# A change to a kernel

A Trainium2 kernel in raw Bass. Each change is traced through the code before it is run; then its result is given, and at the end why.

## The inputs

The reference program's inputs, by name, type and shape:

~~~text
x: float32 [4, 256, 256]
ctx_2048: float32 [4, 64, 256]
mask_BxS2_ik0: int32 [4, 64]
mask_Bx1xSxS2_ff0: float32 [4, 1, 256, 64]
mask_BxS2_bf1: bool [4, 64]
L0_xattn_q_w: float32 [256, 256]
L0_xattn_q_b: float32 [256]
L0_xattn_kv_w: float32 [256, 512]
L0_xattn_kv_b: float32 [512]
L0_xattn_out_w: float32 [256, 256]
L0_xattn_out_b: float32 [256]
L0_xattn_postnorm_w: float32 [256]
L0_xattn_mlp_w1: float32 [256, 1024]
L0_xattn_mlp_b1: float32 [1024]
L0_xattn_mlp_w2: float32 [1024, 256]
L0_xattn_mlp_b2: float32 [256]
L1_xattn_Wq: float32 [256, 256]
L1_xattn_bq: float32 [256]
L1_xattn_Wk: float32 [256, 64]
L1_xattn_bk: float32 [64]
L1_xattn_Wv: float32 [256, 64]
L1_xattn_bv: float32 [64]
L1_xattn_Wo: float32 [256, 256]
L1_xattn_bo: float32 [256]
L1_xattn_gamma: float32 [256]
L1_xattn_beta: float32 [256]
L2_xattn_ln1_scale: float32 [256]
L2_xattn_ln1_offset: float32 [256]
L2_xattn_wq1: float32 [256, 2048]
L2_xattn_bq1: float32 [2048]
L2_xattn_wk1: float32 [256, 2048]
L2_xattn_bk1: float32 [2048]
L2_xattn_wv1: float32 [256, 2048]
L2_xattn_bv1: float32 [2048]
L2_xattn_wo1: float32 [2048, 256]
L2_xattn_bo1: float32 [256]
L2_xattn_bias_k1: float32 [1, 1, 16, 128]
L2_xattn_bias_v1: float32 [1, 1, 16, 128]
L2_xattn_ln2_scale: float32 [256]
L2_xattn_ln2_offset: float32 [256]
L2_xattn_wq2: float32 [256, 2048]
L2_xattn_bq2: float32 [2048]
L2_xattn_wk2: float32 [256, 2048]
L2_xattn_bk2: float32 [2048]
L2_xattn_wv2: float32 [256, 2048]
L2_xattn_bv2: float32 [2048]
L2_xattn_wo2: float32 [2048, 256]
L2_xattn_bo2: float32 [256]
L2_xattn_bias_k2: float32 [1, 1, 16, 128]
L2_xattn_bias_v2: float32 [1, 1, 16, 128]
L2_xattn_ln_mlp_scale: float32 [256]
L2_xattn_ln_mlp_offset: float32 [256]
L2_xattn_w_fc1: float32 [256, 1024]
L2_xattn_b_fc1: float32 [1024]
L2_xattn_w_fc2: float32 [1024, 256]
L2_xattn_b_fc2: float32 [256]
L3_xattn_ln1_w: float32 [256]
L3_xattn_ln1_b: float32 [256]
L3_xattn_q_w: float32 [256, 256]
L3_xattn_q_b: float32 [256]
L3_xattn_k_w: float32 [256, 256]
L3_xattn_k_b: float32 [256]
L3_xattn_v_w: float32 [256, 256]
L3_xattn_v_b: float32 [256]
L3_xattn_cproj_w: float32 [256, 256]
L3_xattn_cproj_b: float32 [256]
L3_xattn_ln2_w: float32 [256]
L3_xattn_ln2_b: float32 [256]
L3_xattn_fc_w: float32 [256, 1024]
L3_xattn_fc_b: float32 [1024]
L3_xattn_proj_w: float32 [1024, 256]
L3_xattn_proj_b: float32 [256]
~~~

## The kernel

This version passes the check below. Parts that the changes do not touch are left out, as marked.

~~~python
from contextlib import ExitStack
import concourse.bass as bass
from concourse import mybir
P = 128
B, S, D, T = 4, 256, 256, 64
NQ = B * S // P
NC = D // P
F = 4 * D
NF = F // P
H0 = 16
H2, DH2 = 16, 128
NK2 = B * T + 1
# ... lines 13 to 19 left out
GROUP = 4
DIRECT = 4
# ... lines 22 to 28 stand in the diff
ACT = mybir.ActivationFunctionType
AX = mybir.AxisListType.X
# ... lines 31 to 45 left out
ROWS = ["L0_out_b", "L0_mlp_b2", "L1_bo", "L1_gamma", "L1_beta", "L2_bo1", "L2_bo2", "L2_b_fc2",
        "L3_cproj_b", "L3_proj_b"]
def column_table():
    at, n = {}, 0
# ... lines 50 to 52 left out
        at[name] = (n, k)
# ... lines 54 to 57 left out
        self.filled, self.drained = filled, drained
# ... lines 59 to 61 left out
        self.tiles = {}
    def take(self, key, drains=1, among=(0, 1, 2)):
        s = next(x for x in self.order if x in among)
        before = self.owed[s]
# ... lines 66 to 69 left out
        self.tiles[key] = (s, self.uses[s], self.owed[s])
        return s, before
    def slot(self, key):
        return self.tiles[key][0]
    def full(self, key):
        s, n, _ = self.tiles[key]
        return self.filled[s], n
    def empty(self, key):
        s, _, n = self.tiles[key]
        return self.drained[s], n
def build(nc, t, out):
    ctx = ExitStack()
    with ctx:
        def sb(name, shape, dt=F32):
            return ctx.enter_context(nc.sbuf_tensor(name, shape, dt))
        def sem(name):
            return ctx.enter_context(nc.semaphore(name))
        wide_ps = ctx.enter_context(nc.psum_tensor("wide_ps", [P, 3, 1024], F32))
        narrow_ps = ctx.enter_context(nc.psum_tensor("narrow_ps", [P, 2, 512], F32))
        wide = Ring([sem(f"wide{i}_filled") for i in range(3)], [sem(f"wide{i}_drained") for i in range(3)])
        narrow = Ring([sem(f"narrow{i}_filled") for i in range(2)], [sem(f"narrow{i}_drained") for i in range(2)])
# ... lines 91 to 97 left out
        rows = sb("rows", [P, len(ROWS), D])
        mask1 = sb("mask1", [P, NQ, T])
        mask3 = sb("mask3", [P, B, T])
        xB = sb("xB", [P, NQ, D])
        xn = sb("xn", [P, NQ, D])
        ctxT = sb("ctxT", [P, NC, B * T])
        ctxD = sb("ctxD", [P, NC, B, 2, T])
# ... lines 105 to 118 left out
        wkrep = sb("wkrep", [P, NC, NC, P])
        bvhot = sb("bvhot", [P, H2, 32])
        vwb = sb("vwb", [P, D])
        HEAD = 528
        headbuf = sb("headbuf", [P, 2 * HEAD])
        kT2 = headbuf[:, 0:NC * B * T].rearrange("p (c n) -> p c n", c=NC)
        with ExitStack() as twins:
            def twin(name, shape):
                return twins.enter_context(nc.sbuf_tensor(name, shape, F32R))
            xq_r = twin("xq_r", [P, 4112])
            actT_r = twin("actT_r", [P, NC, B * S])
            wstream_r = twin("wstream_r", [P, 8192])
# ... lines 131 to 143 stand in the diff
        mask0i = probs[32:33, 0, 0:B * T].bitcast(I32)
        mask3i = headbuf[:, 640:640 + B * T // 4].bitcast(U8)
        xparts = [xq_r[:, 0:2048].rearrange("p (c n) -> p c n", c=NC), actT_r]
        with ExitStack() as first:
            def sb0(name, shape, dt=F32R):
                return first.enter_context(nc.sbuf_tensor(name, shape, dt))
# ... lines 150 to 156 left out
            vctx0 = [vpad_mem[:, 1024 + 256 * b:1280 + 256 * b] for b in range(B)]
            keysum = sb0("keysum0", [P, 4, 2, S], F32)
# ... lines 159 to 165 stand in the diff
        ctx_exp = [wsmall[:, i * 512:(i + 1) * 512] for i in range(4)]
        qscratch = nc.dram_tensor("qscratch", (GROUPS0, QK_ROWS, 8, S), F32).ap()
        kscratch = nc.dram_tensor("kscratch", (GROUPS0, QK_ROWS, 8, KEYS0), F32).ap()
        w0 = wstream
# ... lines 170 to 191 stand in the diff
        out_w1 = wsmall[:, 768:1280].rearrange("p (c n) -> p c n", c=NC)
        vpad1 = region[:, 0:2048].rearrange("p (b r n) -> p b r n", b=B, r=16)
# ... lines 194 to 199 left out
        def kv_weights(a, h):
            g, o = 4 * a + h // GROUP, h % GROUP * P
            at = [w[:, g % 2 * 4096 + 1024:g % 2 * 4096 + 3072].rearrange("p (m c n) -> p m c n", m=2, c=NC)[:, :, :, o:o + P]
                  for w in (wstream, wstream_r)]
            high = probs_r[:, h % 2, 0:512].rearrange("p (m c n) -> p m c n", m=2, c=NC)
            return at[0], high, at[1]
        w3 = [wsmall[:, i * 512:(i + 1) * 512].rearrange("p (c n) -> p c n", c=NC) for i in range(4)]
# ... lines 207 to 213 stand in the diff
        link_pool = sem("pool_step")
# ... lines 215 to 225 left out
        xn_ready = sem("xn_ready")
        x2_ready = sem("x2_ready")
        x_split = sem("mlp_input_split")
        w_high = sem("mlp_weights_high")
        w_split = sem("mlp_weights_split")
        hidden_split = sem("hidden_split")
# ... lines 232 to 239 left out
        prob_ready = sem("probs_normalized")
# ... lines 241 to 247 left out
        def column(name, i=0):
            r = colrow[name][0] + i
            return col[:, r // P, r % P:r % P + 1]
# ... lines 251 to 256 left out
        base = {}
        probcount = [0]
        shiftcount = [0]
        at = 0
# ... lines 261 to 332 left out
        def done3(step):
            return step - 3 if 0 <= step - 3 < NQ else None
        qoff = lambda q: slice(q * P, (q + 1) * P)
# ... lines 336 to 343 left out
        def _(pe):
            mm = nc.tensor.matmul
            def take_wide(key, drains=1, among=(0, 1, 2)):
                s, before = wide.take(key, drains, among)
                if before:
                    pe.wait_ge(wide.drained[s], before)
                return wide_ps[:, s, :], wide.filled[s]
            def take_narrow(key, drains=1, among=(0, 1)):
                s, before = narrow.take(key, drains, among)
                if before:
                    pe.wait_ge(narrow.drained[s], before)
                return narrow_ps[:, s, :], narrow.filled[s]
            def turn(key, src, ready=None, drains=1, halves=(0, 1), among=(0, 1, 2)):
                for half in halves:
                    ps, filled = take_wide((key, half), drains, among)
                    for j in range(4):
# ... lines 360 to 362 left out
                        for c in range(NC):
                            m = nc.tensor.transpose(ps[:, c * 512 + j * P:c * 512 + (j + 1) * P],
                                                    src[:, q, c * P:(c + 1) * P], ident[:])
# ... lines 366 to 439 stand in the diff
                m.then_inc(filled, 1)
# ... lines 441 to 447 left out
            def keys_small(layer, wk):
                ps, filled = take_wide(("k", layer), 2)
                for c in range(NC):
                    for kc in range(NC):
                        m = mm(ps[:, c * 256:(c + 1) * 256], wk(kc, c), ctxT[:, kc, :], start=kc == 0, stop=kc == NC - 1)
                m.then_inc(filled, 1)
# ... lines 454 to 525 left out
                tiles = [take_quarter(("S", step, i)) for i in range(2)]
# ... lines 527 to 603 left out
            for s in range(2):
                pe.wait_ge(quarter.drained[s], quarter.owed[s])
            pe.wait_ge(load["cols"], 16)
            def small_keys1():
                pe.wait_ge(wk_ready, 2)
                keys_small(1, lambda kc, c: wkrep[:, kc, c, :])
# ... lines 610 to 619 stand in the diff
                ps, filled = take_wide(("S", base["1"] + i), among=SCORES)
# ... lines 621 to 720 left out
            def attend2(a):
# ... lines 722 to 724 left out
                for step in range(-3, NQ + 1):
# ... lines 726 to 736 left out
                    if step >= 1:
# ... lines 738 to 748 left out
                        mm(ps[:, 0:D], probsbT[:, u % 2, :], vwb[:, :], start=False, stop=True).then_inc(filled, 1)
# ... lines 750 to 754 left out
            attend2(1)
# ... lines 756 to 774 stand in the diff
                pe.wait_ge(*wide.empty(("T", u)))
                if q == 0:
                    pe.wait_ge(*wide.empty(("v", 3)))
                for c in range(NC):
                    for j in range(4):
# ... lines 780 to 797 stand in the diff
                return dst, src.rearrange("(c p) n -> p c n", p=P)
# ... lines 799 to 802 left out
            sp.dma_start(*halves(q_w0, t["L0_xattn_q_w"])).then_inc(load["q_w0"], 16)
# ... lines 804 to 854 left out
            for g in range(8):
# ... lines 856 to 869 left out
                if g == 3:
                    sp.wait_ge(*narrow.full(("proj", 1, NQ - 1)))
                    for w, key in zip(w3, ("q_w", "k_w", "v_w", "cproj_w")):
                        sp.dma_start(*halves(w, t["L3_xattn_" + key])).then_inc(load["w3"], 16)
# ... lines 874 to 882 stand in the diff
            sp.wait_ge(stored, 16 * NQ)
        @block.scalar
        def _(act):
            act.dma_start(mask0i, t["mask_BxS2_ik0"].rearrange("(a b) k -> a (b k)", a=1)).then_inc(load["mask0"], 16)
            act.dma_start(ctxT[:], t["ctxT"].rearrange("(c p) n -> p c n", p=P)).then_inc(load["ctxT"], 16)
            act.dma_start(col[:].rearrange("p a n -> p (a n)"), t["cols"]).then_inc(load["cols"], 16)
            def evac(dst, src, ring, key, **kw):
                nc.scalar.activation(dst, src, ACT.Identity, **kw).then_inc(ring.drained[ring.slot(key)], 1)
            def turned(key, dst):
# ... lines 892 to 895 left out
            def norm_turned(k, w, b, halves=(0, 1)):
                for half in halves:
                    key = (("ln", k), half)
                    act.wait_ge(*wide.full(key))
                    for c in range(NC):
                        kw = {"scale": column(w, c)}
                        if b:
# ... lines 903 to 935 stand in the diff
                act.wait_ge(*wide.full(key))
                evac(probsT[:, u % 2, :], wide_ps[:, wide.slot(key), :], wide, key)
# ... lines 938 to 994 left out
            def keys_small(layer, kb):
                key = ("k", layer)
                act.wait_ge(*wide.full(key))
                for c in range(NC):
                    evac(kT2[:, c, :], wide_ps[:, wide.slot(key), c * 256:(c + 1) * 256], wide, key, bias=column(kb, c))
# ... lines 1000 to 1008 left out
            for step in range(STEPS0):
                exp0(step)
                for job in side0(step):
                    side0_copy(job)
# ... lines 1013 to 1021 stand in the diff
                    attended(1, *units1[step - 2], "L1_bv")
# ... lines 1023 to 1034 left out
            def weights_high(a, h):
# ... lines 1036 to 1038 left out
                loaded, high, _ = kv_weights(a, h)
# ... lines 1040 to 1061 left out
            def attend2(a):
                u0 = base["2a" if a == 0 else "2b"]
                for step in range(-2, NQ):
# ... lines 1065 to 1068 left out
                    if a == 1 and 2 <= step < 6:
                        if step == 2:
                            act.wait_ge(load["mlp2"], 32)
                            act.wait_ge(*wide.full(("VW", 1, 7)))
                        mlp_high(nc.scalar.copy, 1, step - 2).then_inc(w_high, 1)
            precompute2(0)
            attend2(0)
            precompute2(1)
# ... lines 1077 to 1102 stand in the diff
            chain = [0]
            def link(ins):
                chain[0] += 1
                ins.then_inc(link_dve, 1)
                dve.wait_ge(link_dve, chain[0])
            def stat(k, q):
                src, eps = NORMS[k]
# ... lines 1110 to 1115 left out
            def norm(k, q):
                src, _ = NORMS[k]
# ... lines 1118 to 1124 left out
            NORMS = [(xB, 1e-6), (xA, 1e-6), (xB, 1e-5), (xB, 1e-5), (xB, 1e-5), (xB, 1e-5), (xB, 1e-5)]
# ... lines 1126 to 1133 left out
            def add_residual(key, dst, q, n):
                dve.wait_ge(*narrow.full(key))
                dve.wait_ge(row_added, n * NQ + q + 1)
                v.tensor_tensor(dst[:, q, :], narrow_ps[:, narrow.slot(key), 0:D], dst[:, q, :], ALU.add
                                ).then_inc(narrow.drained[narrow.slot(key)], 1)
            def weights_low(n, chunk):
                dve.wait_ge(w_high, 4 * n + chunk + 1)
                mlp_low(v, n, chunk).then_inc(w_split, 1)
            def x_parts(n, half, ready):
                for key in ready:
                    dve.wait_ge(*key)
                cols = slice(half * 512, (half + 1) * 512)
                v.tensor_copy(xparts[0][:, :, cols], actT[:, :, cols]).then_inc(x_split, 1)
# ... lines 1147 to 1168 stand in the diff
                key = ("S", u)
                dve.wait_ge(*wide.full(key))
                if u >= 2:
                    dve.wait_ge(prob_ready, probcount[u - 2])
# ... lines 1173 to 1184 left out
            def middle(u, n_scores):
                dve.wait_ge(exp_done, shiftcount[u + 1])
                s3 = scoresb[:, u % 3, 0:16 * n_scores].rearrange("p (h k) -> p h k", h=16)
                first = DIRECT if n_scores == T else 0
                link(v.tensor_reduce(sums[:, u % 3, first:], s3[:, first:], AX, ALU.add))
                v.reciprocal(rcp[:, u % 3, :], sums[:, u % 3, :]).then_inc(rcp_ready, 1)
# ... lines 1191 to 1266 left out
            for step in (STEPS0 - 2, STEPS0 - 1):
                for i in range(2):
                    dve.wait_ge(*quarter.empty(("S", step, i)))
                dve.wait_ge(*narrow.full(("ao", 0, *group0(GROUPS0 - 2))))
# ... lines 1271 to 1273 left out
            def last_projections0(fp):
                if fp < 2:
# ... lines 1276 to 1282 stand in the diff
                dve.wait_ge(kv_high, a * H2 + h + 1)
                loaded, high, low = kv_weights(a, h)
                for m in range(2):
                    ins = v.tensor_tensor(low[:, m], loaded[:, m], high[:, m].bitcast(F32), ALU.subtract)
# ... lines 1287 to 1383 left out
            for b in range(B):
                for i in range(2):
                    dst = diagonal(region, 12288 + b * 256 + 16 * i, [(P, NC), (32, 4), (1, 16)])
# ... lines 1387 to 1406 stand in the diff
            chain = [0]
            def link(ins):
                chain[0] += 1
                ins.then_inc(link_pool, 1)
                pool.wait_ge(link_pool, chain[0])
# ... lines 1412 to 1417 left out
            def add_row(q, dst, src, name):
                g.tensor_tensor(dst[:, q, :], src[:, q, :], row(name), ALU.add).then_inc(row_added, 1)
            def rstd_of(k, q):
                pool.wait_ge(stat_ready, k * NQ + q + 1)
                g.tensor_tensor(rstd[:, q:q + 1], veps[:, q:q + 1], mhalf[:], ALU.pow).then_inc(rstd_ready, 1)
            def stream_norm(k, q, before, name):
                if q is not None:
                    rstd_of(k, q)
                if before is not None and name:
                    pool.wait_ge(xn_ready, k * NQ + before + 1)
                    add_row(before, xB, xB, name)
            def shift(u, n_scores):
                pool.wait_ge(max_ready, u + 1)
                s3 = scoresb[:, u % 3, 0:16 * n_scores].rearrange("p (h k) -> p h k", h=16)
                first = DIRECT if n_scores == T else 0
                g.tensor_tensor(s3[:, first:], s3[:, first:],
                                mx[:, u % 3, first:].unsqueeze(2).broadcast_to([P, 16 - first, n_scores]), ALU.subtract
                                ).then_inc(shifted, 1)
# ... lines 1436 to 1506 left out
            def attend(first, n, n_scores, k, done, name):
                for step in range(-2, n + 4):
                    if 0 <= step < n:
                        normalize(first + step, n_scores)
                    if step + 2 < n:
                        shift(first + step + 2, n_scores)
                    stream_norm(k, done(step), done(step - 1), name)
            attend(base["1"], len(units1), T, 1, done1, None)
            for q in range(NQ):
                pool.wait_ge(xn_ready, NQ + q + 1)
                link(g.tensor_tensor(xn[:, q, :], xn[:, q, :], row("L1_gamma"), ALU.mult))
                g.tensor_tensor(xB[:, q, :], xn[:, q, :], row("L1_beta"), ALU.add).then_inc(x2_ready, 1)
# ... lines 1519 to 1521 left out
            attend(base["2b"], NQ, 65, 4, done2, "L2_b_fc2")
# ... lines 1523 to 1536 stand in the diff
    values["xT"], values["ctxT"] = tokens.T, context.T
# ... lines 1538 to 1548 left out
    cols = np.zeros((P, 3 * P), np.float32)
    for name, (at, k) in column_table().items():
# ... lines 1551 to 1565 left out
~~~

## The check

Each version is built for the chip and then run in the instruction-level simulator with its race detector on. The run must end, and the outputs must be finite and agree with the reference within bounds. A version can fail by a data race, a semaphore race, a deadlock, NaN or inf, wrong values, a read of memory that it has not written, or a refusal by the build. The simulator fills memory that was never written with NaN and refuses most reads of bytes that still belong to an earlier tile. The race detector takes semaphore waits and drains, with what follows from them, as order. Queue order serves between TensorE's matmuls and transposes, except in the row-tile case below; on another engine it does not order a compute instruction's write after an earlier compute instruction's read, whatever the distance. It also counts as data races, when nothing orders them, two engines on one PSUM bank and 32-partition quadrant, reads included; two matmuls from different row tiles of one tiling mode into one bank and quadrant; and two Pool instructions in which different Q7 cores both read or both write the same 16 partitions, the cores being counted from each operand's start partition. A wait on an engine's compute instruction covers its earlier compute instructions. Most reads of SBUF or PSUM bytes last written under another tensor's name are refused, padding included.

## Change 1, to the kernel above

~~~diff
--- before.py
+++ after.py
@@ -22,7 +22,8 @@
 TURN_AT = ((10, 14), (4, 6))
 NEG0 = -(2.0 ** 100)
 NEG3 = -3.4028234663852886e38
-TURN_UP = (2, 1, 1)
+TURN_UP = (2, 1)
+W1X = 13312
 SCORES, TURNS = (0, 1), (2,)
 ATTENDED, SIDE = (0,), (1,)
 ALU = mybir.AluOpType
@@ -131,13 +132,17 @@
             scoresb_r = twin("scoresb_r", [P, 3, 16 * 65])
             probs_r = twin("probs_r", [P, 2, 1024])
             hidden = twin("hidden", [P, 2, NF, 512])
+            twin("behind_hidden", [P, W1X - 2 * NF * 512])
+            w1x_r = twin("w1x_r", [P, 4096])
         xq = sb("xq", [P, 4112])
         xA = xq[:, 2064:4112].rearrange("p (q d) -> p q d", q=NQ)
         qT = xq[:, 0:2048].rearrange("p (c n) -> p c n", c=NC)
+        qT3 = xq[:, 2064:4112].rearrange("p (c n) -> p c n", c=NC)
         actT = sb("actT", [P, NC, B * S])
         wstream = sb("wstream", [P, 8192])
         scoresb = sb("scoresb", [P, 3, 16 * 65])
         probs = sb("probs", [P, 2, 1024])
+        gelu = sb("gelu", [P, 3, 1024])
         scoresflat = scoresb[:].rearrange("p a n -> p (a n)")
         heads = [headbuf[:, 0:HEAD], headbuf[:, HEAD:2 * HEAD],
                  scoresflat[:, 1024:1024 + HEAD], scoresflat[:, 1024 + HEAD:1024 + 2 * HEAD]]
@@ -159,7 +164,7 @@
             denominv = sb0("denominv0", [P, S], F32)
             ones0 = sb0("ones0", [P, 3, 32], F32)
             vbias0 = sb0("vbias0", [P, D], F32)
-        region = sb("region", [P, 16416])
+        region = sb("region", [P, W1X + 4096])
         maskrow0 = maxrow[32:33, 0, :].bitcast(F32)
         pair_exp = ([scoresb[:, i, 0:1024] for i in range(3)] + [probs[:, i, :] for i in range(2)]
                     + [probsT[:, i, :] for i in range(2)])
@@ -170,22 +175,22 @@
         q_w0 = w0[:, 0:512].rearrange("p (c n) -> p c n", c=NC)
         kv_w0 = w0[:, 512:1536].rearrange("p (c two n) -> p c two n", c=NC, two=2)
         out_w0 = w0[:, 1536:2048].rearrange("p (c n) -> p c n", c=NC)
-        MLP_LOW = [(2048, 4096), (0, 2048), (0, 2048)]
-        MLP_HIGH = [(6144, 0), (4096, 6144), (4096, 6144)]
+        MLP_AT = [[(2048, 6144), (4096, 0)], [(0, 4096), (2048, 6144)], [(0, 2048), (0, 4096)]]
+        def mlp_area(n, which):
+            low, high = MLP_AT[n][which]
+            if (n, which) == (2, 0):
+                return region[:, W1X + low:W1X + low + 2048], w1x_r[:, high:high + 2048], w1x_r[:, low:low + 2048]
+            return wstream[:, low:low + 2048], wstream_r[:, high:high + 2048], wstream_r[:, low:low + 2048]
         def mlp_load(n, which):
-            return wstream[:, MLP_LOW[n][which]:MLP_LOW[n][which] + 2048].rearrange("p (c n) -> p c n", c=(NC, NF)[which])
+            return mlp_area(n, which)[0].rearrange("p (c n) -> p c n", c=(NC, NF)[which])
         def mlp_parts(n, which):
-            return [wstream_r[:, at[n][which]:at[n][which] + 2048].rearrange("p (c n) -> p c n", c=(NC, NF)[which])
-                    for at in (MLP_HIGH, MLP_LOW)]
+            return [part.rearrange("p (c n) -> p c n", c=(NC, NF)[which]) for part in mlp_area(n, which)[1:]]
         def mlp_high(copy, n, chunk):
-            which, o = chunk // 2, chunk % 2 * 1024
-            high, low = MLP_HIGH[n][which] + o, MLP_LOW[n][which] + o
-            return copy(wstream_r[:, high:high + 1024], wstream[:, low:low + 1024])
+            raw, high, _ = (part[:, chunk % 2 * 1024:chunk % 2 * 1024 + 1024] for part in mlp_area(n, chunk // 2))
+            return copy(high, raw)
         def mlp_low(engine, n, chunk):
-            which, o = chunk // 2, chunk % 2 * 1024
-            high, low = MLP_HIGH[n][which] + o, MLP_LOW[n][which] + o
-            return engine.tensor_tensor(wstream_r[:, low:low + 1024], wstream[:, low:low + 1024],
-                                        wstream_r[:, high:high + 1024].bitcast(F32), ALU.subtract)
+            raw, high, low = (part[:, chunk % 2 * 1024:chunk % 2 * 1024 + 1024] for part in mlp_area(n, chunk // 2))
+            return engine.tensor_tensor(low, raw, high.bitcast(F32), ALU.subtract)
         q_w1 = wsmall[:, 0:512].rearrange("p (c n) -> p c n", c=NC)
         k_w1 = wsmall[:, 512:640].rearrange("p (c n) -> p c n", c=NC)
         v_w1 = wsmall[:, 640:768].rearrange("p (c n) -> p c n", c=NC)
@@ -207,7 +212,7 @@
         kbd3 = region[:, 8192:12288].rearrange("p (c b h k) -> p c b h k", c=NC, b=B, h=8)
         vpad3 = region[:, 12288:13312].rearrange("p (b r n) -> p b r n", b=B, r=8)
         load = {k: sem("loaded_" + k) for k in
-                ("x", "xT0", "xT1", "ctxT", "ctxD", "cols", "rows", "xTrest", "mask0", "masks", "v_b0", "q_w0", "k_w0", "v_w0", "out_w0", "mlp0", "w1", "w3", "mlp2", "mlp3")}
+                ("x", "xT0", "xT1", "ctxT", "ctxD", "cols", "rows", "xTrest", "mask0", "masks", "v_b0", "q_w0", "k_w0", "v_w0", "out_w0", "mlp0", "w1", "w3", "mlp2", "mlp3_up", "mlp3_down")}
         ring_loaded = [sem("ring0_loaded"), sem("ring1_loaded")]
         consts = sem("consts_ready")
         link_dve = sem("dve_step")
@@ -366,74 +371,82 @@
                     m.then_inc(filled, 1)
             def norm_turn(k, halves=(0, 1), among=(0, 1, 2)):
                 turn(("ln", k), xn, lambda q: pe.wait_ge(xn_ready, k * NQ + q + 1), 2, halves, among)
-            def queries(layer, w, src_key):
+            def queries1(w, src_key):
                 for c in range(NC):
-                    ps, filled = take_wide(("q", layer, c))
+                    ps, filled = take_wide(("q", 1, c))
                     for half in range(2):
                         pe.wait_ge(*wide.empty((src_key, half)))
                         for kc in range(NC):
                             m = mm(ps[:, half * 512:(half + 1) * 512], w[:, kc, c * P:(c + 1) * P],
                                    actT[:, kc, half * 512:(half + 1) * 512], start=kc == 0, stop=kc == NC - 1)
                     m.then_inc(filled, 1)
+            def queries3(half):
+                ps, filled = take_wide(("q", 3, half), 2)
+                pe.wait_ge(*wide.empty((("ln", 5), half)))
+                for c in range(NC):
+                    for kc in range(NC):
+                        m = mm(ps[:, c * 512:(c + 1) * 512], w3[0][:, kc, c * P:(c + 1) * P],
+                               actT[:, kc, half * 512:(half + 1) * 512], start=kc == 0, stop=kc == NC - 1)
+                m.then_inc(filled, 1)
             PARTS = ((0, 0), (1, 0), (0, 1))
-            def mlp(n, k, between=None, late=None):
-                w1, w2 = mlp_parts(n, 0), mlp_parts(n, 1)
-                def up(half, fp):
-                    ps, filled = take_wide(("up", n, half, fp), 2)
-                    pe.wait_ge(x_split, 2 * (2 * n + half) + 1)
-                    if half == 0 and fp == 0:
-                        pe.wait_ge(w_split, 4 * n + 2)
-                    for j in range(2):
-                        f = 2 * fp + j
-                        for kc in range(NC):
-                            for i, (pw, px) in enumerate(PARTS):
-                                if fp == 0 and j == 0 and kc == 0 and px == 1:
-                                    pe.wait_ge(x_split, 2 * (2 * n + half) + 2)
-                                m = mm(ps[:, j * 512:(j + 1) * 512], w1[pw][:, kc, f * P:(f + 1) * P],
-                                       xparts[px][:, kc, half * 512:(half + 1) * 512],
-                                       start=kc == 0 and i == 0, stop=kc == NC - 1 and i == 2)
-                    m.then_inc(filled, 1)
-                def down(q):
-                    tiles = []
-                    if q == 0:
-                        pe.wait_ge(w_split, 4 * n + 4)
-                    for fs in (range(NF - 2), range(NF - 2, NF)):
-                        for i in range(2):
-                            if 0 in fs:
-                                tiles.append(take_narrow(("down", n, q + i)))
-                            ps, filled = tiles[i]
-                            for f in fs:
-                                if q % 4 == 0 and f % 2 == 0 and i == 0:
-                                    pe.wait_ge(hidden_split, 8 * n + 4 * (q // 4) + f // 2 + 1)
-                                for part, (pw, ph) in enumerate(PARTS):
-                                    m = mm(ps[:, 0:D], hidden[:, ph, f, qoff((q + i) % 4)], w2[pw][:, f, :],
-                                           start=f == 0 and part == 0, stop=f == NF - 1 and part == 2)
-                            if NF - 1 in fs:
-                                m.then_inc(filled, 1)
+            def up(n, half, fp):
+                w1 = mlp_parts(n, 0)
+                ps, filled = take_wide(("up", n, half, fp), 2)
+                pe.wait_ge(x_split, 2 * (2 * n + half) + 1)
+                if half == 0 and fp == 0:
+                    pe.wait_ge(w_split, 4 * n + 2)
+                for j in range(2):
+                    f = 2 * fp + j
+                    for kc in range(NC):
+                        for i, (pw, px) in enumerate(PARTS):
+                            if fp == 0 and j == 0 and kc == 0 and px == 1:
+                                pe.wait_ge(x_split, 2 * (2 * n + half) + 2)
+                            m = mm(ps[:, j * 512:(j + 1) * 512], w1[pw][:, kc, f * P:(f + 1) * P],
+                                   xparts[px][:, kc, half * 512:(half + 1) * 512],
+                                   start=kc == 0 and i == 0, stop=kc == NC - 1 and i == 2)
+                m.then_inc(filled, 1)
+            def down(n, q):
+                w2 = mlp_parts(n, 1)
+                tiles = []
+                if q == 0:
+                    pe.wait_ge(w_split, 4 * n + 4)
+                for fs in (range(NF - 2), range(NF - 2, NF)):
+                    for i in range(2):
+                        if 0 in fs:
+                            tiles.append(take_narrow(("down", n, q + i)))
+                        ps, filled = tiles[i]
+                        for f in fs:
+                            if q % 4 == 0 and f % 2 == 0 and i == 0:
+                                pe.wait_ge(hidden_split, 8 * n + 4 * (q // 4) + f // 2 + 1)
+                            for part, (pw, ph) in enumerate(PARTS):
+                                m = mm(ps[:, 0:D], hidden[:, ph, f, qoff((q + i) % 4)], w2[pw][:, f, :],
+                                       start=f == 0 and part == 0, stop=f == NF - 1 and part == 2)
+                        if NF - 1 in fs:
+                            m.then_inc(filled, 1)
+            def mlp0(between, late):
                 for fp in range(NF // 2):
-                    up(0, fp)
-                    if fp == 0 and late:
+                    up(0, 0, fp)
+                    if fp == 0:
                         late()
-                    if fp == TURN_UP[n]:
-                        norm_turn(k, (1,))
-                up(1, 0)
+                    if fp == TURN_UP[0]:
+                        norm_turn(0, (1,))
+                up(0, 1, 0)
                 for q in range(0, NQ // 2, 2):
-                    down(q)
-                if between:
-                    between()
+                    down(0, q)
+                between()
                 for fp in range(1, NF // 2):
-                    up(1, fp)
+                    up(0, 1, fp)
                 for q in range(NQ // 2, NQ, 2):
-                    down(q)
-            def project(layer, q, w, aokeys):
+                    down(0, q)
+            def project(layer, q, w, aokeys, qT=qT):
                 ps, filled = take_narrow(("proj", layer, q))
                 for key in aokeys:
                     pe.wait_ge(*narrow.empty(key))
                 for c in range(NC):
                     m = mm(ps[:, 0:D], qT[:, c, qoff(q)], w[:, c, :], start=c == 0, stop=c == NC - 1)
                 m.then_inc(filled, 1)
-            def turn_probs(u):
-                ps, filled = take_wide(("T", u), among=TURNS)
+            def turn_probs(u, among=TURNS):
+                ps, filled = take_wide(("T", u), among=among)
                 pe.wait_ge(prob_ready, probcount[u + 1])
                 for j in range(8):
                     m = nc.tensor.transpose(ps[:, j * P:(j + 1) * P], probs[:, u % 2, j * P:(j + 1) * P], ident[:])
@@ -610,10 +623,10 @@
             def last_projections0():
                 side_product0(("proj", NQ - 2), SIDE)
                 side_product0(("proj", NQ - 1), SIDE)
-            mlp(0, 0, small_keys1, last_projections0)
+            mlp0(small_keys1, last_projections0)
             turn("x1T", xA, lambda q: pe.wait_ge(*narrow.empty(("down", 0, q))))
             pe.wait_ge(load["w1"], 16 * 4)
-            queries(1, q_w1, "x1T")
+            queries1(q_w1, "x1T")
             values_small(1, v_w1, 64)
             def scores1(i):
                 q, c = units1[i]
@@ -756,19 +769,18 @@
             pe.wait_ge(load["w3"], 64)
             keys_small(3, lambda kc, c: w3[1][:, kc, c * P:(c + 1) * P])
             values_small(3, w3[2], 256)
-            mlp(1, 4)
-            norm_turn(5)
-            queries(3, w3[0], ("ln", 5))
             def scores3(q):
-                ps, filled = take_wide(("S", base["3"] + q), among=SCORES)
+                ps, filled = take_wide(("S", base["3"] + q))
                 if q == 0:
-                    pe.wait_ge(*wide.empty(("q", 3, 0)))
-                    pe.wait_ge(*wide.empty(("q", 3, 1)))
                     pe.wait_ge(kbd_ready, 4)
+                if q % 4 == 0:
+                    pe.wait_ge(*wide.empty(("q", 3, q // 4)))
                 for c in range(NC):
-                    m = mm(ps[:, c * 512:(c + 1) * 512], qT[:, c, qoff(q)], kbd3[:, c, q // 2, :, :],
+                    m = mm(ps[:, c * 512:(c + 1) * 512], qT3[:, c, qoff(q)], kbd3[:, c, q // 2, :, :],
                            start=True, stop=True)
                 m.then_inc(filled, 1)
+            def turn_probs3(q):
+                turn_probs(base["3"] + q, (0, 1, 2))
             def values3(q):
                 u = base["3"] + q
                 ps, filled = take_narrow(("ao", 3, q), 2)
@@ -780,18 +792,69 @@
                         m = mm(ps[32 * j:32 * j + 32, c * P:(c + 1) * P], vpad3[:, q // 2, 4 * c + j, :],
                                probsT[:, u % 2, (4 * c + j) * P:(4 * c + j + 1) * P], start=True, stop=True)
                 m.then_inc(filled, 1)
-            for step in range(-3, NQ + 2):
-                if step + 3 < NQ:
-                    scores3(step + 3)
-                if 0 <= step < NQ:
-                    turn_probs(base["3"] + step)
-                if 0 <= step - 1 < NQ:
-                    values3(step - 1)
-                if step >= 2:
-                    project(4, step - 2, w3[3], [("ao", 3, step - 2)])
-                if step == NQ:
-                    norm_turn(6, (0,), SCORES)
-            mlp(2, 6)
+            def project3(q):
+                project(4, q, w3[3], [("ao", 3, q)], qT3)
+            up(1, 0, 0)
+            up(1, 0, 1)
+            norm_turn(4, (1,))
+            up(1, 0, 2)
+            up(1, 0, 3)
+            up(1, 1, 0)
+            down(1, 0)
+            down(1, 2)
+            up(1, 1, 1)
+            up(1, 1, 2)
+            norm_turn(5, (0,))
+            up(1, 1, 3)
+            queries3(0)
+            scores3(0)
+            scores3(1)
+            down(1, 4)
+            scores3(2)
+            turn_probs3(0)
+            scores3(3)
+            turn_probs3(1)
+            values3(0)
+            down(1, 6)
+            project3(0)
+            turn_probs3(2)
+            values3(1)
+            project3(1)
+            turn_probs3(3)
+            values3(2)
+            norm_turn(5, (1,))
+            project3(2)
+            values3(3)
+            queries3(1)
+            project3(3)
+            scores3(4)
+            scores3(5)
+            norm_turn(6, (0,))
+            scores3(6)
+            up(2, 0, 0)
+            turn_probs3(4)
+            up(2, 0, 1)
+            turn_probs3(5)
+            values3(4)
+            up(2, 0, 2)
+            project3(4)
+            values3(5)
+            scores3(7)
+            up(2, 0, 3)
+            turn_probs3(6)
+            project3(5)
+            values3(6)
+            down(2, 0)
+            turn_probs3(7)
+            project3(6)
+            values3(7)
+            project3(7)
+            down(2, 2)
+            norm_turn(6, (1,))
+            for fp in range(NF // 2):
+                up(2, 1, fp)
+            down(2, 4)
+            down(2, 6)
         @block.sync
         def _(sp):
             def halves(dst, src):
@@ -874,9 +937,10 @@
             sp.wait_ge(*wide.full(("VW", 1, 5)))
             sp.dma_start(*halves(mlp_load(1, 0), t["L2_xattn_w_fc1"])).then_inc(load["mlp2"], 16)
             sp.dma_start(*halves(mlp_load(1, 1), t["L2_xattn_w_fc2"])).then_inc(load["mlp2"], 16)
-            sp.wait_ge(*narrow.full(("down", 1, NQ - 1)))
-            sp.dma_start(*halves(mlp_load(2, 0), t["L3_xattn_fc_w"])).then_inc(load["mlp3"], 16)
-            sp.dma_start(*halves(mlp_load(2, 1), t["L3_xattn_proj_w"])).then_inc(load["mlp3"], 16)
+            sp.wait_ge(*narrow.full(("proj", 3, NQ - 1)))
+            sp.dma_start(*halves(mlp_load(2, 0), t["L3_xattn_fc_w"])).then_inc(load["mlp3_up"], 16)
+            sp.wait_ge(*wide.full(("up", 1, 1, 3)))
+            sp.dma_start(*halves(mlp_load(2, 1), t["L3_xattn_proj_w"])).then_inc(load["mlp3_down"], 16)
             for q in range(NQ):
                 sp.wait_ge(*narrow.empty(("down", 2, q)))
                 sp.dma_start(out.rearrange("b (h p) d -> p (b h) d", p=P)[:, q, :], xB[:, q, :]).then_inc(stored, 16)
@@ -903,33 +967,37 @@
                             kw["bias"] = column(b, c)
                         evac(actT[:, c, half * 512:(half + 1) * 512],
                              wide_ps[:, wide.slot(key), c * 512:(c + 1) * 512], wide, key, **kw)
-            def queries(layer, b):
+            def queries1(b):
                 for c in range(NC):
-                    key = ("q", layer, c)
+                    key = ("q", 1, c)
                     act.wait_ge(*wide.full(key))
                     evac(qT[:, c, :], wide_ps[:, wide.slot(key), :], wide, key, bias=column(b, c))
-            def mlp(n, func, b1, turned, between=None):
-                if n == 0:
-                    act.wait_ge(*narrow.full(("ao", 0, B - 1, NC - 1)))
-                else:
-                    act.wait_ge(prob_ready, probcount[base["3"] if n == 1 else len(probcount) - 1])
+            def queries3(half):
+                key = ("q", 3, half)
+                act.wait_ge(*wide.full(key))
+                for c in range(NC):
+                    evac(qT3[:, c, half * 512:(half + 1) * 512], wide_ps[:, wide.slot(key), c * 512:(c + 1) * 512],
+                         wide, key, bias=column("L3_q_b", c))
+            def up(n, half, fp, func, b1):
+                key = ("up", n, half, fp)
+                i = 8 * n + 4 * half + fp
+                act.wait_ge(*wide.full(key))
+                if i >= 3:
+                    act.wait_ge(hidden_split, i - 2)
+                for j in range(2):
+                    f = 2 * fp + j
+                    nc.scalar.activation(gelu[:, i % 3, j * 512:(j + 1) * 512],
+                                         wide_ps[:, wide.slot(key), j * 512:(j + 1) * 512], func,
+                                         bias=column(b1, f)).then_inc(wide.drained[wide.slot(key)], 1)
+            def mlp0(between):
                 for half in range(2):
                     for fp in range(NF // 2):
-                        key = ("up", n, half, fp)
-                        i = 4 * half + fp
-                        act.wait_ge(*wide.full(key))
-                        if i >= 3:
-                            act.wait_ge(hidden_split, 8 * n + i - 2)
-                        for j in range(2):
-                            f = 2 * fp + j
-                            nc.scalar.activation(scoresb[:, i % 3, j * 512:(j + 1) * 512],
-                                                 wide_ps[:, wide.slot(key), j * 512:(j + 1) * 512], func,
-                                                 bias=column(b1, f)).then_inc(wide.drained[wide.slot(key)], 1)
-                        if n == 0 and i < 2:
-                            mlp_high(nc.scalar.copy, 0, 2 + i).then_inc(w_high, 1)
-                        if i == TURN_UP[n]:
-                            norm_turned(*turned, (1,))
-                        if i == NF // 2 and between:
+                        up(0, half, fp, ACT.Gelu_apprx_tanh, "L0_mlp_b1")
+                        if half == 0 and fp < 2:
+                            mlp_high(nc.scalar.copy, 0, 2 + fp).then_inc(w_high, 1)
+                        if half == 0 and fp == TURN_UP[0]:
+                            norm_turned(0, "L0_postnorm_w", None, (1,))
+                        if half == 1 and fp == 0:
                             between()
             def probs_turned(u):
                 key = ("T", u)
@@ -1013,9 +1081,9 @@
                 if step in (16, 22):
                     act.wait_ge(load["mlp0"], 32)
                     mlp_high(nc.scalar.copy, 0, step // 22).then_inc(w_high, 1)
-            mlp(0, ACT.Gelu_apprx_tanh, "L0_mlp_b1", (0, "L0_postnorm_w", None), lambda: keys_small(1, "L1_bk"))
+            mlp0(lambda: keys_small(1, "L1_bk"))
             turned("x1T", actT)
-            queries(1, "L1_bq")
+            queries1("L1_bq")
             n1 = len(units1)
             for step in range(-2, n1 + 2):
                 if step - 2 >= 0:
@@ -1077,26 +1145,72 @@
             attend2(1)
             norm_turned(4, "L2_ln_mlp_scale", "L2_ln_mlp_offset", (0,))
             keys_small(3, "L3_k_b")
-            mlp(1, ACT.Gelu, "L2_b_fc1", (4, "L2_ln_mlp_scale", "L2_ln_mlp_offset"))
-            norm_turned(5, "L3_ln1_w", "L3_ln1_b")
-            queries(3, "L3_q_b")
-            for step in range(-2, NQ + 2):
-                if step >= 2:
-                    key = ("ao", 3, step - 2)
-                    act.wait_ge(*narrow.full(key))
-                    for c in range(NC):
-                        evac(qT[:, c, qoff(step - 2)], narrow_ps[:, narrow.slot(key), c * P:(c + 1) * P], narrow, key,
-                             bias=column("L3_v_b", c))
-                if 0 <= step < NQ:
-                    probs_turned(base["3"] + step)
-                if step + 2 < NQ:
-                    exp(base["3"] + step + 2, 1024)
-                if 4 <= step < 8:
-                    act.wait_ge(load["mlp3"], 32)
-                    mlp_high(nc.scalar.copy, 2, step - 4).then_inc(w_high, 1)
-                if step == NQ + 1:
-                    norm_turned(6, "L3_ln2_w", "L3_ln2_b", (0,))
-            mlp(2, ACT.Gelu_apprx_tanh, "L3_fc_b", (6, "L3_ln2_w", "L3_ln2_b"))
+            def attended3(q):
+                key = ("ao", 3, q)
+                act.wait_ge(*narrow.full(key))
+                for c in range(NC):
+                    evac(qT3[:, c, qoff(q)], narrow_ps[:, narrow.slot(key), c * P:(c + 1) * P], narrow, key,
+                         bias=column("L3_v_b", c))
+            def turned3(q):
+                probs_turned(base["3"] + q)
+            def exp3(q):
+                exp(base["3"] + q, 1024)
+            def up1(half, fp):
+                up(1, half, fp, ACT.Gelu, "L2_b_fc1")
+            def up2(half, fp):
+                up(2, half, fp, ACT.Gelu_apprx_tanh, "L3_fc_b")
+            def weights_high2(chunk):
+                act.wait_ge(load["mlp3_up" if chunk < 2 else "mlp3_down"], 16)
+                mlp_high(nc.scalar.copy, 2, chunk).then_inc(w_high, 1)
+            up1(0, 0)
+            up1(0, 1)
+            norm_turned(4, "L2_ln_mlp_scale", "L2_ln_mlp_offset", (1,))
+            up1(0, 2)
+            weights_high2(0)
+            up1(0, 3)
+            weights_high2(1)
+            up1(1, 0)
+            up1(1, 1)
+            up1(1, 2)
+            norm_turned(5, "L3_ln1_w", "L3_ln1_b", (0,))
+            up1(1, 3)
+            queries3(0)
+            exp3(0)
+            exp3(1)
+            exp3(2)
+            turned3(0)
+            turned3(1)
+            attended3(0)
+            exp3(3)
+            weights_high2(2)
+            turned3(2)
+            attended3(1)
+            weights_high2(3)
+            turned3(3)
+            attended3(2)
+            norm_turned(5, "L3_ln1_w", "L3_ln1_b", (1,))
+            attended3(3)
+            queries3(1)
+            exp3(4)
+            norm_turned(6, "L3_ln2_w", "L3_ln2_b", (0,))
+            exp3(5)
+            exp3(6)
+            up2(0, 0)
+            turned3(4)
+            up2(0, 1)
+            turned3(5)
+            attended3(4)
+            up2(0, 2)
+            attended3(5)
+            up2(0, 3)
+            exp3(7)
+            turned3(6)
+            attended3(6)
+            turned3(7)
+            attended3(7)
+            norm_turned(6, "L3_ln2_w", "L3_ln2_b", (1,))
+            for fp in range(NF // 2):
+                up2(1, fp)
         @block.vector
         def _(dve):
             v = nc.vector
@@ -1147,22 +1261,24 @@
                 dve.wait_ge(x_split, 2 * (2 * n + half) + 1)
                 v.tensor_tensor(xparts[1][:, :, cols], actT[:, :, cols], xparts[0][:, :, cols].bitcast(F32), ALU.subtract
                                 ).then_inc(x_split, 1)
-            def mlp(n, k, residual, late=None):
+            def hidden_parts(n, half, fp):
+                if half and fp == 0:
+                    dve.wait_ge(*narrow.full(("down", n, NQ // 2 - 1)))
+                dve.wait_ge(*wide.empty(("up", n, half, fp)))
+                src = gelu[:, (8 * n + 4 * half + fp) % 3].rearrange("p (f n) -> p f n", f=2)
+                high, low = (hidden[:, part, 2 * fp:2 * fp + 2, :] for part in range(2))
+                link(v.tensor_copy(high, src))
+                v.tensor_tensor(low, src, high.bitcast(F32), ALU.subtract).then_inc(hidden_split, 1)
+            def mlp0(residual, late):
                 for half in range(2):
-                    if half:
-                        dve.wait_ge(*narrow.full(("down", n, NQ // 2 - 1)))
                     for fp in range(NF // 2):
-                        if late and half == 0 and fp < 3:
+                        if half == 0 and fp < 3:
                             late(fp)
-                        dve.wait_ge(*wide.empty(("up", n, half, fp)))
-                        src = scoresb[:, (4 * half + fp) % 3, 0:1024].rearrange("p (f n) -> p f n", f=2)
-                        high, low = (hidden[:, part, 2 * fp:2 * fp + 2, :] for part in range(2))
-                        link(v.tensor_copy(high, src))
-                        v.tensor_tensor(low, src, high.bitcast(F32), ALU.subtract).then_inc(hidden_split, 1)
-                        if half == 0 and fp < 2 and n != 1:
-                            weights_low(n, 2 + fp)
-                        if half == 0 and fp == TURN_UP[n]:
-                            x_parts(n, 1, [wide.empty((("ln", k), 1))])
+                        hidden_parts(0, half, fp)
+                        if half == 0 and fp < 2:
+                            weights_low(0, 2 + fp)
+                        if half == 0 and fp == TURN_UP[0]:
+                            x_parts(0, 1, [wide.empty((("ln", 0), 1))])
                     for q in range(half * NQ // 2, (half + 1) * NQ // 2):
                         residual(q)
             def front(u, n, scale, addend, n_scores, bias=None):
@@ -1276,7 +1392,7 @@
                     side0_copy(("proj", NQ - 2 + fp))
                 else:
                     norm(0, NQ - 1)
-            mlp(0, 0, lambda q: add_residual(("down", 0, q), xA, q, 1), last_projections0)
+            mlp0(lambda q: add_residual(("down", 0, q), xA, q, 1), last_projections0)
             dve.wait_ge(load["masks"], 32)
             link(v.tensor_scalar(mask3[:].rearrange("p b k -> p (b k)"), mask3i, 0, NEG3, ALU.is_equal, ALU.mult))
             def kv_low(a, h):
@@ -1387,20 +1503,91 @@
                     src = ps[:, b * 256:(b + 1) * 256].rearrange("p (c j two d) -> p c j two d", c=NC, two=2, d=16)[:, :, :, i, :]
                     v.tensor_copy(dst[64 * i:64 * i + 64], src[64 * i:64 * i + 64]
                                   ).then_inc(wide.drained[wide.slot(("v", 3))], 1)
-            mlp(1, 4, lambda q: stream_norm(5, q, q - 1 if q else None, ("down", 1, q), xB, 5))
-            norm(5, NQ - 1)
-            for step in range(-2, NQ + 4):
-                if 0 <= step < NQ:
-                    middle(base["3"] + step, T)
-                if step + 2 < NQ:
-                    q = step + 2
-                    front(base["3"] + q, 1024, 0.25, mask3[:, q // 2, :].unsqueeze(1).broadcast_to([P, 16, T]), T)
-                if 5 <= step < 7:
-                    weights_low(2, step - 5)
-                q = done3(step)
-                stream_norm(6, q, done3(step - 1), ("proj", 4, q), xB, 6)
+            def front3(q):
+                front(base["3"] + q, 1024, 0.25, mask3[:, q // 2, :].unsqueeze(1).broadcast_to([P, 16, T]), T)
+            def middle3(q):
+                middle(base["3"] + q, T)
+            def down1(q):
+                add_residual(("down", 1, q), xB, q, 5)
+                dve.wait_ge(*narrow.empty(("down", 1, q)))
+                stat(5, q)
+            def proj3(q):
+                add_residual(("proj", 4, q), xB, q, 6)
+                dve.wait_ge(*narrow.empty(("proj", 4, q)))
+                stat(6, q)
+            def down2(q):
+                add_residual(("down", 2, q), xB, q, 7)
+            hidden_parts(1, 0, 0)
+            hidden_parts(1, 0, 1)
+            x_parts(1, 1, [wide.empty((("ln", 4), 1))])
+            hidden_parts(1, 0, 2)
+            hidden_parts(1, 0, 3)
+            down1(0)
+            down1(1)
+            norm(5, 0)
+            down1(2)
+            norm(5, 1)
+            down1(3)
+            norm(5, 2)
+            norm(5, 3)
+            hidden_parts(1, 1, 0)
+            hidden_parts(1, 1, 1)
+            hidden_parts(1, 1, 2)
+            hidden_parts(1, 1, 3)
+            front3(0)
+            front3(1)
+            middle3(0)
+            front3(2)
+            middle3(1)
+            down1(4)
+            down1(5)
+            middle3(2)
+            front3(3)
+            norm(5, 4)
+            norm(5, 5)
+            down1(6)
+            down1(7)
+            middle3(3)
+            norm(5, 6)
+            norm(5, 7)
+            proj3(0)
+            proj3(1)
+            norm(6, 0)
+            proj3(2)
+            norm(6, 1)
+            proj3(3)
+            norm(6, 2)
+            norm(6, 3)
+            front3(4)
+            front3(5)
             x_parts(2, 0, [wide.empty((("ln", 6), 0))])
-            mlp(2, 6, lambda q: add_residual(("down", 2, q), xB, q, 7))
+            middle3(4)
+            front3(6)
+            middle3(5)
+            hidden_parts(2, 0, 0)
+            hidden_parts(2, 0, 1)
+            middle3(6)
+            front3(7)
+            proj3(4)
+            hidden_parts(2, 0, 2)
+            proj3(5)
+            norm(6, 4)
+            hidden_parts(2, 0, 3)
+            norm(6, 5)
+            middle3(7)
+            down2(0)
+            down2(1)
+            proj3(6)
+            proj3(7)
+            norm(6, 6)
+            norm(6, 7)
+            down2(2)
+            down2(3)
+            x_parts(2, 1, [wide.empty((("ln", 6), 1))])
+            for fp in range(NF // 2):
+                hidden_parts(2, 1, fp)
+            for q in range(NQ // 2, NQ):
+                down2(q)
         @block.gpsimd
         def _(pool):
             g = nc.gpsimd
@@ -1523,14 +1710,74 @@
             pool.wait_ge(*narrow.full(("proj", 3, NQ - 1)))
             g.memset(region[:, 12288:13312], 0.0).then_inc(vzero, 1)
             spread_keys(3, kbd3, head16, 8)
-            for q in range(NQ + 1):
-                stream_norm(5, q if q < NQ else None, q - 1 if q else None, "L3_cproj_b")
-            attend(base["3"], NQ, T, 6, done3, "L3_proj_b")
+            def row5(q):
+                pool.wait_ge(xn_ready, 5 * NQ + q + 1)
+                add_row(q, xB, xB, "L3_cproj_b")
+            def row6(q):
+                pool.wait_ge(xn_ready, 6 * NQ + q + 1)
+                add_row(q, xB, xB, "L3_proj_b")
+            def shift3(q):
+                shift(base["3"] + q, T)
+            def normalize3(q):
+                normalize(base["3"] + q, T)
+            def weights_low2(chunk):
+                pool.wait_ge(w_high, 4 * 2 + chunk + 1)
+                pool.wait_ge(w_split, 4 * 2 + chunk)
+                mlp_low(g, 2, chunk).then_inc(w_split, 1)
+            weights_low2(0)
+            weights_low2(1)
+            for q in range(NQ // 2):
+                rstd_of(5, q)
+                if q:
+                    row5(q - 1)
+            row5(3)
+            shift3(0)
+            shift3(1)
+            normalize3(0)
+            shift3(2)
+            normalize3(1)
+            rstd_of(5, 4)
+            rstd_of(5, 5)
+            normalize3(2)
+            shift3(3)
+            row5(4)
+            row5(5)
+            weights_low2(2)
+            rstd_of(5, 6)
+            rstd_of(5, 7)
+            normalize3(3)
+            row5(6)
+            row5(7)
+            rstd_of(6, 0)
+            rstd_of(6, 1)
+            row6(0)
+            rstd_of(6, 2)
+            row6(1)
+            rstd_of(6, 3)
+            row6(2)
+            row6(3)
+            shift3(4)
+            shift3(5)
+            normalize3(4)
+            weights_low2(3)
+            shift3(6)
+            normalize3(5)
+            normalize3(6)
+            shift3(7)
+            rstd_of(6, 4)
+            rstd_of(6, 5)
+            row6(4)
+            row6(5)
+            normalize3(7)
+            rstd_of(6, 6)
+            rstd_of(6, 7)
+            row6(6)
+            row6(7)
 def kernel(**inputs):
     import numpy as np
     import concourse.bacc as bacc
     from concourse.bass_utils import run_bass_kernel_spmd
-    nc = bacc.Bacc("TRN2", target_bir_lowering=False, num_devices=1)
+    nc = bacc.Bacc("TRN2", target_bir_lowering=False, num_devices=1, dynamic_dma_scratch_size=256)
     arrays, args = {}, {}
     values = {name: np.ascontiguousarray(value) for name, value in inputs.items()}
     tokens, context = values["x"].reshape(B * S, D), values["ctx_2048"].reshape(B * T, D)
~~~

### Trace

1. Diff, in order.
- Constants: `TURN_UP` shortened to two entries; `W1X = 13312`.
- Twins: `behind_hidden` of `W1X - 2 * NF * 512` = 5120 floats and `w1x_r` of 4096 follow `hidden`. `qT3` is a view of `xq[:, 2064:4112]`. `gelu` [P, 3, 1024] is allocated after `probs`.
- `region` grows from 16416 to 17408 floats.
- `MLP_AT` / `mlp_area` give raw, high and low areas; (2, 0) uses `region` and `w1x_r`.
- `mlp3` splits into `mlp3_up` and `mlp3_down`.
- PE: `queries1`, `queries3`, free `up`/`down`, `mlp0`, and a hand-written order for layer 3 and MLP 1 and 2.
- SP: two loads with new waits.
- ACT: GELU output goes to `gelu` in place of `scoresb`; the `ao` and `prob_ready` waits go; hand-written order.
- DVE: `hidden_parts` reads `gelu`; hand-written order.
- Pool: `weights_low2`, `row5`, `row6`, hand-written order.
- Builder: `dynamic_dma_scratch_size=256`.

2. Semaphore counts. DVE runs `down1(0)` to `down1(7)` and then `proj3(0)` to `proj3(7)`, so `stat(5, q)` and `stat(6, q)` come in numerical order. The `norm` calls run (5,0..7), (6,0..7). Pool's `row5(0..7)` then `row6(0..7)` match `row_added` thresholds `6 * NQ + q + 1` and `7 * NQ + q + 1`. `w_high` reaches 9 to 12 by `weights_high2(0..3)`, and `weights_low2` waits for 9 to 12 and for `w_split` 8 to 11. PE waits 10 at `up(2, 0, 0)` and 12 at `down(2, 0)`. These counts agree.

3. Does `norm_turned(5, ..., (0,))` overwrite `actT` half 0 while `up(1, 0, *)` still reads its twin `actT_r`? PE issues `norm_turn(5, (0,))` after `up(1, 0, 3)`, and ACT waits for that turn's `filled`, which covers PE's earlier instructions. Half 1 is turned after `up(1, 1, 3)`. `norm_turn(6, (0,))` follows `queries3(1)`, so both reads of `actT` by the queries are covered. The line `act.wait_ge(*wide.full(key))` closes it.

4. Why is `qT3` moved? `xparts[0]` is `xq_r[:, 0:2048]`, the same bytes as `qT`. `up(1, 1, 3)` runs before `queries3(0)`, but `x_parts(2, 0, ...)` writes half 0 while `project3(4)` to `project3(7)` are still due. `qT3` takes the bytes of `xA`, named `xq` like its reads, and `xA`'s last printed use is layer 1. No conflict shows here.

5. Addresses of the twins. `wstream_r` and `wstream` must share bytes, since `mlp_low` writes `wstream_r[:, low:...]` and reads `wstream[:, low:...]` in place. So tensors opened after `twins` closes take the twins' addresses from the same start. In floats from that start:
- twins: `xq_r` 4112, `actT_r` 2048 (to 6160), `wstream_r` 8192 (to 14352), `scoresb_r` 3120 (to 17472), `probs_r` 2048 (to 19520), `hidden` 8192 (19520 to 27712), `behind_hidden` 5120 (to 32832), `w1x_r` 4096 (32832 to 36928).
- later tensors: `xq` 4112, `actT` to 6160, `wstream` to 14352, `scoresb` to 17472, `probs` to 19520, and now `gelu` 3072 (19520 to 22592).

All these lines are printed with nothing between, and each size is a multiple of 16 floats (64 bytes), the same in both lists. So `gelu` starts where `hidden` starts.

6. Is that overlap intended? Before the change nothing stood between `probs` and the `first` stack, and `region` came after `first` closed, so `hidden` was `region[:, 0:8192]`. The new length `W1X - 2 * NF * 512` places `w1x_r` exactly `W1X` past `hidden`, which coincides with `region[:, W1X:]` only if `region` starts at `hidden`. With `gelu` inserted, `region` starts at 22592, and `region[:, 13312:]` starts at 35904, not at 32832. There is no twin of 3072 floats before `hidden`. The two lists are out of step by `gelu`.

7. First trip of MLP 0. ACT's `up(0, 0, 0, ...)` has i = 0 and writes `gelu[:, 0, 0:1024]`, floats 19520 to 20544. DVE `hidden_parts(0, 0, 0)` waits for `wide.empty(("up", 0, 0, 0))`, then
`src = gelu[:, 0]` and `high = hidden[:, 0, 0:2, :]`, floats 19520 to 20544: the same bytes.
`link(v.tensor_copy(high, src))` rounds in place, and the bytes now belong to `hidden`. `link` waits for that copy. Then `v.tensor_tensor(low, src, high.bitcast(F32), ALU.subtract)` reads `src` under the name `gelu`, whose bytes were last written under `hidden`. The check refuses such a read. Even if it did not, `low` would be zero, since both operands are the rounded value.

8. Could this first trip be spared by a write under `gelu` between? The next writer of `gelu[:, 0]` is i = 3, held by `act.wait_ge(hidden_split, 1)`, which the refused instruction itself increments. No. So the refusal does not depend on the schedule.

9. Later trips, for completeness. fp = 1 has gelu slot 1 and `hidden[:, 0, 2:4]`, again the same bytes; fp = 2 likewise. At fp = 3, i = 3, ACT writes slot 0 over `hidden[:, 0, 0:2]`, which PE's `down(0, 0)` must still read as the high part. That would corrupt the product and also leave a read under the wrong name.

10. The second shifted pair. For (2, 0), raw is `region[:, 13312:15360]` at 35904 to 37952; `low` is `w1x_r[:, 0:2048]` at 32832 to 34880, that is `region` 10240 to 12288, half of `kbd3` (8192 to 12288). `high` is `w1x_r[:, 2048:4096]`, `region` 12288 to 14336, over `vpad3` and half of the raw weights. `weights_high2(0)` would damage `vpad3` and the raw chunk. This comes later than step 7.

11. Does anything stop the kernel earlier? Space: `gelu` adds 12288 bytes and `region` 3968, together 16256 per partition; the scratch argument appears to give memory back in exchange. The Trainium skill's SBUF page gives 224 KiB active with a 16 KiB descriptor scratch, so a small scratch could pay for this; the sizes of the other tensors, and of `first`, are left out, so the total cannot be formed. Operand legality: `weights_low2` on Pool uses SBUF operands only, and Pool may not touch PSUM, which it does not here. The dropped `ao` wait: PE issues the products of attention 0 before `up(0, 0, 0)`, whose `filled` ACT waits for.

12. Weighing. The overlap of `gelu` with `hidden` is met in the first GELU tile of MLP 0, before any of the reordered layer-3 work, on every schedule. The shifted `w1x_r` and the overwritten high parts come after it. The forecast is a refused read: `src` of the subtraction in `hidden_parts(0, 0, 0)` lies in bytes last written under `hidden`. A build refusal for space is the main alternative that cannot be excluded.

Verdict before the run: it reads memory that it has not written, or goes out of bounds (chance of passing: 4 in 100).

### Result

The version read memory that it had not written, or went out of bounds.

~~~text
RuntimeError: Attempt to read data for sbuf tensor gelu (id: 48) accessed memory that's potentially conflicting with
  - hidden (line 128, 
~~~

## Trying a fix

Steps 5 to 7 found this: `gelu`, 3072 floats, has no counterpart before `hidden`, so `src` in `hidden_parts` reads bytes that `tensor_copy(high, src)` wrote. The cut message names exactly `gelu` and `hidden`. A 3072-float placeholder twin restores both alignments; removing `gelu` would undo the change.

~~~diff
--- before.py
+++ after.py
@@ -132,4 +132,5 @@
             scoresb_r = twin("scoresb_r", [P, 3, 16 * 65])
             probs_r = twin("probs_r", [P, 2, 1024])
+            twin("beside_gelu", [P, 3 * 1024])
             hidden = twin("hidden", [P, 2, NF, 512])
             twin("behind_hidden", [P, W1X - 2 * NF * 512])
~~~

The placeholder puts `hidden` at float 22592, where `region` starts, and `w1x_r` at 35904, the address of `region[:, W1X:]`. `gelu` then shares bytes with neither, which also clears step 10. The twins end at 40000 floats, exactly where `region` ends, so the peak of those two lists does not grow. The risk left is a count, race or deadlock in the hand-written order of layer 3, which the refused read kept from running. Chance of passing: 82 in 100.

The patched version passed the check.

The run confirms that the twin `beside_gelu` removes the refused read, and that nothing else in the change fails the check; the patched version was not run on a chip. It cures the fault and gives up no overlap or part of the change. "removing `gelu` would undo the change" is too strong: it would take back one part. `gelu` could also be allocated before the twins or after `region`.

## Why change 1 failed

The rule that decides, from the check's description, is that most reads of SBUF or PSUM bytes last written under another tensor's name are refused, this subtraction's read of `src` among them. Before the change the GELU output went to `scoresb`, which does not overlap `hidden`.

A chip would be harmed too (not run): the code subtracts the rounded value from itself, so the low parts of the first GELU tiles are lost.

The trace in hindsight. The forecast was right; steps 5 and 7 decided it.

Step 10 is false in "`weights_high2(0)` would damage `vpad3` and the raw chunk". Chunk 0 writes `region` floats 12288 to 13312, exactly `vpad3`; raw chunk 0 lies at 13312 to 14336 and is overwritten by `weights_high2(1)`. Step 4's reason for moving `qT3` does not hold either: `x_parts(2, 0, ...)` writes columns 0 to 511 of each `c`, while `project3(4)` to `project3(7)` read columns 512 to 1023; its finding of no conflict stands.

The shifted `w1x_r`, which no run showed as a failure, is gone in the patched version, where `region` starts at `hidden`.

Step 11's order of attention 0 before `up(0, 0, 0)` rests on left-out lines. Its doubt about space is settled: the run got past allocation.

To carry over. When a buffer is added to a list of tensors that must lie over an earlier list of twins, add up both lists in order and check that every later pair still starts at the same address and that the new buffer covers no live twin.
